# Set-up DMA order: table zeroing spread out and paced on the sync queue, bias placement moved to the scalar queue

A Trainium2 kernel in raw Bass, reviewed for correctness before it was run.

## The reference

~~~python
import numpy as np
import jax
import jax.numpy as jnp
def _softmax(x, axis=-1):
    return jax.nn.softmax(x, axis=axis)
def _gelu(x):
    return jax.nn.gelu(x, approximate=True)
def _silu(x):
    return jax.nn.silu(x)
def _sigmoid(x):
    return jax.nn.sigmoid(x)
def _layernorm(x, axis=-1, eps=1e-05):
    m = jnp.mean(x, axis=axis, keepdims=True)
    v = jnp.var(x, axis=axis, keepdims=True)
    return (x - m) / jnp.sqrt(v + eps)
def _scatter_add(tgt, idx, src, axis=0):
    return tgt.at[idx].add(src)
def _segment_sum(src, seg, n):
    return jax.ops.segment_sum(src, seg, n)
kernel_name = 'mk_gnn_resnorm_d1_gnn_r32_957e03'
def setup_inputs(seed: int=0):
    np.random.seed(seed)
    _w = jnp.asarray
    def _rec_inputs():
        import jax
        import jax.numpy as jnp
        _gk = jax.random.key(seed)
        x = -0.000202 + 1 * jax.random.normal(jax.random.fold_in(_gk, 1), (50000, 128), jnp.float32)
        src = jax.random.randint(jax.random.fold_in(_gk, 2), (50000,), 0, 50000, jnp.int32)
        dst = jnp.minimum((50000 * jax.random.uniform(jax.random.fold_in(_gk, 3), (50000,)) ** 2.0).astype(jnp.int32), 49999)
        _o = jnp.argsort(dst, stable=True)
        src = src[_o]
        dst = dst[_o]
        edge_weight = jax.random.uniform(jax.random.fold_in(_gk, 12), (50000,), jnp.float32, 0.0, 0.999998)
        return (x, src, dst, edge_weight)
    x, src, dst, edge_weight = _rec_inputs()
    def _L0_gnn_setup():
        import jax, jax.numpy as jnp
        import numpy as np
        N, E, H = (50000, 25000, 128)
        LN_EPS = 1e-05
        def layer_norm(x, gamma, beta):
            mu = jnp.mean(x, axis=-1, keepdims=True)
            var = jnp.mean((x - mu) ** 2, axis=-1, keepdims=True)
            return (x - mu) * jax.lax.rsqrt(var + LN_EPS) * gamma + beta
        key = jax.random.key(seed)
        ks = jax.random.split(key, 8)
        sc = 1.0 / np.sqrt(2 * H)
        return {'x': jax.random.normal(ks[0], (N, H), dtype=jnp.float32), 'edge_index': jax.random.randint(ks[1], (2, E), 0, N, dtype=jnp.int64), 'edge_weights': jax.random.uniform(ks[2], (E,), dtype=jnp.float32), 'msg_w': jax.random.normal(ks[3], (2 * H, H), dtype=jnp.float32) * sc, 'msg_b': jnp.zeros((H,), jnp.float32), 'msg_g': jnp.ones((H,), jnp.float32), 'msg_beta': jnp.zeros((H,), jnp.float32), 'upd_w': jax.random.normal(ks[4], (2 * H, H), dtype=jnp.float32) * sc, 'upd_b': jnp.zeros((H,), jnp.float32), 'upd_g': jnp.ones((H,), jnp.float32), 'upd_beta': jnp.zeros((H,), jnp.float32), 'gate_w': jax.random.normal(ks[5], (H, 1), dtype=jnp.float32) / np.sqrt(H), 'gate_b': jnp.zeros((1,), jnp.float32)}
    _L0_gnn_all = _L0_gnn_setup()
    _L0_gnn_in = {k: v for k, v in _L0_gnn_all.items() if k in ('msg_w', 'msg_b', 'msg_g', 'msg_beta', 'upd_w', 'upd_b', 'upd_g', 'upd_beta', 'gate_w', 'gate_b')}
    del _L0_gnn_all
    return {'x': x, 'src': src, 'dst': dst, 'edge_weight': edge_weight, 'L0_gnn_msg_w': _L0_gnn_in['msg_w'], 'L0_gnn_msg_b': _L0_gnn_in['msg_b'], 'L0_gnn_msg_g': _L0_gnn_in['msg_g'], 'L0_gnn_msg_beta': _L0_gnn_in['msg_beta'], 'L0_gnn_upd_w': _L0_gnn_in['upd_w'], 'L0_gnn_upd_b': _L0_gnn_in['upd_b'], 'L0_gnn_upd_g': _L0_gnn_in['upd_g'], 'L0_gnn_upd_beta': _L0_gnn_in['upd_beta'], 'L0_gnn_gate_w': _L0_gnn_in['gate_w'], 'L0_gnn_gate_b': _L0_gnn_in['gate_b']}
def reference(x, src, dst, edge_weight, L0_gnn_msg_w, L0_gnn_msg_b, L0_gnn_msg_g, L0_gnn_msg_beta, L0_gnn_upd_w, L0_gnn_upd_b, L0_gnn_upd_g, L0_gnn_upd_beta, L0_gnn_gate_w, L0_gnn_gate_b):
    import jax
    import jax.numpy as jnp
    def _L0_gnn_ref(x, edge_index, edge_weights, msg_w, msg_b, msg_g, msg_beta, upd_w, upd_b, upd_g, upd_beta, gate_w, gate_b):
        import jax, jax.numpy as jnp
        import numpy as np
        N, E, H = (50000, 25000, 128)
        LN_EPS = 1e-05
        def layer_norm(x, gamma, beta):
            mu = jnp.mean(x, axis=-1, keepdims=True)
            var = jnp.mean((x - mu) ** 2, axis=-1, keepdims=True)
            return (x - mu) * jax.lax.rsqrt(var + LN_EPS) * gamma + beta
        num_nodes = x.shape[0]
        src, dst = (edge_index[0], edge_index[1])
        em = jnp.concatenate([x[src], x[dst]], axis=-1)
        em = jax.nn.relu(layer_norm(em @ msg_w + msg_b, msg_g, msg_beta))
        em = em * edge_weights[:, None]
        msgs = jax.ops.segment_sum(em, dst, num_segments=num_nodes)
        counts = jax.ops.segment_sum(jnp.ones((src.shape[0], 1), x.dtype), dst, num_segments=num_nodes)
        valid = (counts > 0).astype(x.dtype)
        messages = msgs / (counts + 1e-08) * valid
        gate = jax.nn.sigmoid(x @ gate_w + gate_b)
        combined = jnp.concatenate([x, messages], axis=-1)
        h_new = jax.nn.relu(layer_norm(combined @ upd_w + upd_b, upd_g, upd_beta))
        return gate * h_new + (1.0 - gate) * x
    edge_index = jnp.stack([src, dst])
    x = _layernorm(x + _L0_gnn_ref(x, edge_index, edge_weight, L0_gnn_msg_w, L0_gnn_msg_b, L0_gnn_msg_g, L0_gnn_msg_beta, L0_gnn_upd_w, L0_gnn_upd_b, L0_gnn_upd_g, L0_gnn_upd_beta, L0_gnn_gate_w, L0_gnn_gate_b), axis=-1)
    return x
_drawn_inputs = setup_inputs
def setup_inputs(seed=0):
    import zlib
    import numpy as np
    out = dict(_drawn_inputs(seed))
    spreads = {'L0_gnn_msg_b': (0.0, 0.8),
     'L0_gnn_msg_g': (1.0, 0.6),
     'L0_gnn_msg_beta': (0.0, 0.8),
     'L0_gnn_upd_b': (0.0, 0.1),
     'L0_gnn_upd_g': (1.0, 0.2),
     'L0_gnn_upd_beta': (0.0, 0.297)}
    factors = {}
    for name, (base, spread) in spreads.items():
        noise = np.random.default_rng([zlib.crc32(name.encode()), seed]).standard_normal(out[name].shape)
        drawn = base * np.exp(spread * noise) if base else spread * noise
        out[name] = jnp.asarray(drawn.astype(out[name].dtype))
    for name, factor in factors.items():
        out[name] = (out[name] * factor).astype(out[name].dtype)
    return out
~~~

## The kernel before

This version passed the check below.

Parts that the change does not touch are left out, as marked.

~~~python
import numpy as np
import concourse.bass as bass
from concourse import mybir
from contextlib import ExitStack
P = 128
F32 = mybir.dt.float32
BF16 = mybir.dt.bfloat16
I32 = mybir.dt.int32
ALU = mybir.AluOpType
ACT = mybir.ActivationFunctionType
AX = mybir.AxisListType
EPS = 1e-5
COUNT_EPS = 1e-8
def build(nc, x, src, dst, edge_w, msg_w, msg_b, msg_g, msg_beta, upd_w, upd_b, upd_g, upd_beta, gate_w, gate_b, out):
    N, H = x.shape
    E = src.shape[0]
    assert H == P
    BODY = 8
    PAIRS = BODY // 2
    BODIES = -(-E // (P * BODY))
    TILES = BODIES * BODY
    BE = P * BODY
    REST = E - (BODIES - 1) * BE
    LAG = 7
    ROW = H + 1
    SPACE = P * TILES
    TROWS = SPACE + BE
    assert SPACE >= N + P and 0 < REST <= BE and BE == 1024
    LATER = 1.0 / 1024
    ZC = 16
    ZROWS = TROWS // (P * ZC)
    assert ZROWS * P * ZC == TROWS
    GT = 8
    GN = GT * P
    GROUPS = -(-N // GN)
    assert GROUPS == BODIES
    UT = 2
    UNITS = PAIRS * GROUPS
    DELAY = 2 * PAIRS
    PEELED = 5
    XRING = 8
    DEPTH = 9
    table = nc.dram_tensor("table", [TROWS, ROW], F32).ap()
    ctx = ExitStack()
    with ctx:
        def sb(name, shape, dt=F32):
            return ctx.enter_context(nc.sbuf_tensor(name, shape, dt))
        def sem(name):
            return ctx.enter_context(nc.semaphore(name))
        ident = sb("ident", [P, P])
        order = sb("order", [P, P])
        ones3 = sb("ones3", [3, P], BF16)
        zeros = sb("zeros", [P, ZROWS * ROW])
        eps_c = sb("eps_c", [P, 1])
        zero_c = sb("zero_c", [P, 1])
# ... lines 56 to 69 left out
        bias_u = sb("bias_u", [1, 2 * H])
        part_m = sb("part_m", [1, 3, 2 * H], BF16)
        part_u = sb("part_u", [1, 3, 2 * H], BF16)
        bias3_m = sb("bias3_m", [3, 2 * H], BF16)
        bias3_u = sb("bias3_u", [3, 2 * H], BF16)
        src_raw = sb("src_raw", [BODIES, BE], I32)
        dst_raw = sb("dst_raw", [BODIES, BE], I32)
# ... lines 77 to 92 left out
        rows = sb("rows", [P, BODY, 2, H])
        xT = sb("xT", [P, 2, 4 * P])
        same = sb("same", [P, 4, P])
        dup = sb("dup", [P, BODY])
        pick = sb("pick", [P, BODY])
        scat_i = sb("scat_i", [P, BODY], I32)
        sumsq = sb("sumsq", [P, BODY])
        std = sb("std", [P, BODY])
        rstd = sb("rstd", [P, BODY])
        junk = sb("junk", [P, 2, P])
        z = sb("z", [P, 4, P])
        em = sb("em", [P, 4, P])
        stage = sb("stage", [P, BODY, ROW])
        x_early = sb("x_early", [P, 2, GT, H])
        dot_junk = sb("dot_junk", [P, GT, H])
        dots = sb("dots", [P, 2, GT])
        gates = sb("gates", [P, GROUPS * GT])
        xg = sb("xg", [P, XRING, UT, H])
        tg = sb("tg", [P, XRING, UT, ROW])
        cnt = sb("cnt", [P, 4, 3, UT])
        mg = sb("mg", [P, 4, UT, H])
        nT = sb("nT", [P, 2, 2 * UT, P])
        hg = sb("hg", [P, 4, UT, H])
        yg = sb("yg", [P, 4, UT, H])
        og = sb("og", [P, 4, UT, H])
        nsq = sb("nsq", [P, UT, H])
        ss_u = sb("ss_u", [P, 4, UT])
        std_u = sb("std_u", [P, 4, UT])
        rstd_u = sb("rstd_u", [P, 4, UT])
        gate = sb("gate", [P, 2, GT])
        keep = sb("keep", [P, 2, GT])
        stats = sb("stats", [P, 2, UT, 6])
        mv = sb("mv", [P, 4, UT, 2])
        std_o = sb("std_o", [P, 4, UT])
        rstd_o = sb("rstd_o", [P, 4, UT])
        psum = ctx.enter_context(nc.psum_tensor("psum", [P, 8, 512], F32))
        bank = [psum[:, i, :] for i in range(8)]
        XTb, Yb, Db, Ab = bank[0:4]
        XTn, Yn = bank[4:6], bank[6:8]
        loaded_idx = sem("loaded_idx")
        loaded_w = sem("loaded_w")
        filled = sem("filled")
        setup_step = sem("setup_step")
        zeroed = sem("zeroed")
        consts = sem("consts")
        setup = sem("setup")
        parts_ready = sem("parts_ready")
        bias_placed = sem("bias_placed")
        idx_staged = sem("idx_staged")
        key_staged = sem("key_staged")
        gathered = [sem(f"gathered{u}") for u in range(BODY)]
        transposed = sem("transposed")
        xT_ready = sem("xT_ready")
        y_ready = sem("y_ready")
        squared = sem("squared")
        std_ready = sem("std_ready")
        same_made = sem("same_made")
        picked = sem("picked")
        scat_ready = sem("scat_ready")
        rstd_made = sem("rstd_made")
        z_made = sem("z_made")
        em_made = sem("em_made")
        summed = sem("summed")
        staged = sem("staged")
        scattered = sem("scattered")
        raw_f = sem("raw_f")
        turned = sem("turned")
        tabled = sem("tabled")
        redo_ready = sem("redo_ready")
        redo_summed = sem("redo_summed")
        early_loaded = [sem(f"early_loaded{i}") for i in range(2)]
        padded = sem("padded")
        dots_made = sem("dots_made")
        gates_made = sem("gates_made")
        unit_loaded = [sem(f"unit_loaded{i}") for i in range(XRING)]
        cnt_step = sem("cnt_step")
        scale_ready = sem("scale_ready")
        mean_made = sem("mean_made")
        n_transposed = sem("n_transposed")
        n_xT = sem("n_xT")
        n_y = sem("n_y")
        n_squared = sem("n_squared")
        n_std = sem("n_std")
        n_rstd = sem("n_rstd")
        n_gate = sem("n_gate")
        n_z = sem("n_z")
        n_h = sem("n_h")
        n_sum = sem("n_sum")
        n_stats = sem("n_stats")
        n_mv = sem("n_mv")
        o_std = sem("o_std")
        o_rstd = sem("o_rstd")
        o_done = sem("o_done")
        stored = [sem(f"stored{i}") for i in range(4)]
        block = ctx.enter_context(nc.Block())
        def await_next(eng, sem, count, due, by):
            if isinstance(count, int):
                eng.wait_ge(sem, count)
            else:
                eng.wait_ge(sem, due)
                eng.reg_add(due, due, by)
        def bodies(eng, body, turn=None):
            for i in range(PEELED):
                body(i, i % 2)
            with eng.Fori(0, (BODIES - PEELED) // 2) as h:
                body(2 * h + PEELED, 1)
                body(2 * h + (PEELED + 1), 0)
        def tail(turn):
            for j in range(PAIRS * BODIES - DELAY, UNITS + DEPTH):
                turn(j, j % XRING)
        def once_more(eng, unit, prepare=None, finish=None):
            eng.wait_ge(redo_ready, 4)
            flag = eng.value_load(redo[0:1, 0:1])
            with eng.If(flag > 0):
                if prepare:
                    prepare()
                with eng.Fori(0, GROUPS // 2) as h:
                    for a in range(2):
                        for k in range(PAIRS):
                            s = (PAIRS * (GROUPS + a) + k) % XRING
                            unit(2 * PAIRS * h + (UNITS + PAIRS * a + k), s, 2 * h + a)
                for k in range(PAIRS):
                    unit(2 * UNITS - PAIRS + k, (2 * UNITS - PAIRS + k) % XRING, GROUPS - 1)
                if finish:
                    finish()
        def there(n):
            return not isinstance(n, int) or 0 <= n < UNITS
        def reused(n, ring):
            return not isinstance(n, int) or n >= ring
        def filled_to(n, slot, ring, by):
            return by // ring * (n - slot) + by
        def unit_rows(a, base, kk):
            return a[bass.ds(base, GN), :].rearrange("(p c h) n -> p c (h n)", c=PAIRS, h=UT)[:, kk, :]
        @block.sync
        def _(sp):
            sp.wait_ge(padded, 2)
            for t, a in ((src_raw, src), (dst_raw, dst)):
                sp.dma_start(t[0:BODIES - 1, :], a[0:E - REST].rearrange("(b e) -> b e", e=BE)).then_inc(loaded_idx, 16)
                sp.dma_start(t[BODIES - 1:BODIES, 0:REST], a[E - REST:E].rearrange("(b e) -> b e", b=1)).then_inc(loaded_idx, 16)
            sp.wait_ge(padded, 3)
            sp.dma_start(raw3[0:BODIES - 1, 2, :], edge_w[0:E - REST].rearrange("(b e) -> b e", e=BE)).then_inc(loaded_idx, 16)
            sp.dma_start(raw3[BODIES - 1:BODIES, 2, 0:REST], edge_w[E - REST:E].rearrange("(b e) -> b e", b=1)).then_inc(loaded_idx, 16)
            sp.wait_ge(filled, 1)
            zview = table.rearrange("(p c r) n -> p c (r n)", c=ZC, r=ZROWS)
            for c in range(ZC):
                sp.dma_start(zview[:, c, :], zeros[:, :]).then_inc(zeroed, 16)
            sp.wait_ge(parts_ready, 6)
            for j in range(3):
                sp.dma_start(bias3_m[j:j + 1, :], part_m[:, j, :]).then_inc(bias_placed, 16)
                sp.dma_start(bias3_u[j:j + 1, :], part_u[:, j, :]).then_inc(bias_placed, 16)
            def base_of(m):
                if isinstance(m, int):
                    return max(N - GN * (m + 1), 0)
                return sp.snap(m * -GN + (N - GN))
            def load_early(m, a, base):
                if not isinstance(m, int) or m >= 2:
                    sp.wait_ge(dots_made, GT * (m - 1))
                sp.dma_start(x_early[:, a, :, :].rearrange("p t n -> p (t n)"),
                             x[bass.ds(base, GN), :].rearrange("(p t) n -> p (t n)", t=GT)).then_inc(early_loaded[a], 16)
            def load(n, q, table_base, base, scattered_to=None):
                if reused(n, XRING):
                    used = n - 7 if isinstance(n, int) else sp.snap(n - 7)
                if q % PAIRS == 0 and scattered_to is not None:
                    sp.wait_ge(scattered, scattered_to)
                if reused(n, XRING):
                    sp.wait_ge(n_sum, used)
                sp.dma_start(tg[:, q, :, :].rearrange("p t n -> p (t n)"), unit_rows(table, table_base, q % PAIRS)).then_inc(unit_loaded[q], 16)
                sp.dma_start(xg[:, q, :, :].rearrange("p t n -> p (t n)"), unit_rows(x, base, q % PAIRS)).then_inc(unit_loaded[q], 16)
            def last_stores(n):
                for c in range(n - 4, n):
                    sp.wait_ge(stored[c % 4], filled_to(c, c % 4, 4, 16))
            def store(n, q, last, base):
                sp.wait_ge(o_done, n + 1)
                if last and q % PAIRS == 0:
                    last_stores(n)
                sp.dma_start(unit_rows(out, base, q % PAIRS),
                             og[:, q % 4, :, :].rearrange("p t n -> p (t n)")).then_inc(stored[q % 4], 16)
            def turn(j, q, i, bases):
                if there(j):
                    if q % PAIRS == 0 and not (isinstance(j, int) and j in (0, UNITS - PAIRS)):
                        sp.reg_sub(table_row, table_row, table_step)
                    last = isinstance(j, int) and j >= UNITS - PAIRS
                    load(j, q, table_last if last else sp.snap(table_row), bases[0], 16 * BODY * (i - 1))
                if there(j - 9):
                    back = 5 if q % PAIRS == 0 else 4
                    store(j - 9, (q - 9) % XRING, isinstance(i, int) and i - back == GROUPS - 1, bases[back - 3])
            load_early(0, 0, base_of(0))
            load_early(1, 1, base_of(1))
            sp.wait_ge(redo_ready, 4)
            table_row = sp.alloc_register("table_row")
            sp.reg_mov(table_row, sp.value_load(redo[0:1, 1:2], min_val=0, max_val=SPACE))
            table_step = sp.value_load(redo[0:1, 2:3], min_val=0, max_val=GN)
            table_last = sp.value_load(redo[0:1, 3:4], min_val=0, max_val=SPACE)
            def body(i, a):
                bases = base_of(i - 2), base_of(i - 4), base_of(i - 5), base_of(i + 1)
                for k in range(PAIRS):
                    turn(PAIRS * i + (k - DELAY), (PAIRS * a + k) % XRING, i, bases)
                    if k == 0 and (not isinstance(i, int) or 1 <= i < GROUPS - 1):
                        load_early(i + 1, 1 - a, bases[3])
            for i in range(PEELED):
                body(i, i % 2)
            with sp.Fori(0, (BODIES - PEELED) // 2 - 1) as h:
                body(2 * h + PEELED, 1)
                body(2 * h + (PEELED + 1), 0)
            for i in range(BODIES - 2, BODIES):
                body(i, i % 2)
            tail(lambda j, q: turn(j, q, j // PAIRS + 2, (base_of(j // PAIRS), base_of(j // PAIRS - 2), base_of(j // PAIRS - 3))))
            last_stores(UNITS)
            def unit(n, q, m):
                if q % PAIRS == 0:
                    again[0] = base_of(m)
                load(n, q, again[0], again[0])
                store(n, q, isinstance(m, int), again[0])
            again = [None]
            once_more(sp, unit, finish=lambda: last_stores(2 * UNITS))
        @block.gpsimd
        def _(pool):
            slot_used = pool.alloc_register("slot_used")
            before = pool.alloc_register("before")
            pool.reg_mov(slot_used, BODY * PEELED - BODY + 1)
            pool.reg_mov(before, 16 * (BODY * PEELED - LAG))
            nc.gpsimd.memset(src_raw[:, :], 0).then_inc(padded, 1)
            nc.gpsimd.memset(dst_raw[:, :], N + P - 1).then_inc(padded, 1)
            nc.gpsimd.memset(raw3[:, 2, :], 0.0).then_inc(padded, 1)
            nc.gpsimd.memset(reverse[:, :], 0.0).then_inc(consts, 1)
            nc.gpsimd.memset(ident[:, :], 0.0).then_inc(consts, 1)
            nc.gpsimd.memset(order[:, :], 1.0).then_inc(consts, 1)
            pool.wait_ge(consts, 3)
            nc.gpsimd.affine_select(out=reverse[:, :], in_=reverse[:, :], compare_op=ALU.not_equal, fill=1.0,
                                    base=1 - BODIES, pattern=[[1, BODIES]], channel_multiplier=1).then_inc(consts, 1)
            nc.gpsimd.affine_select(out=ident[:, :], in_=ident[:, :], compare_op=ALU.not_equal, fill=1.0,
                                    base=0, pattern=[[-1, P]], channel_multiplier=1).then_inc(consts, 1)
            nc.gpsimd.affine_select(out=order[:, :], in_=order[:, :], compare_op=ALU.is_ge, fill=LATER,
                                    base=0, pattern=[[1, P]], channel_multiplier=-1).then_inc(consts, 1)
            nc.gpsimd.iota(spare_row[:, :], pattern=[[0, 1]], base=N, channel_multiplier=1,
                           allow_small_or_imprecise_dtypes=True).then_inc(consts, 1)
            nc.gpsimd.iota(bound_t[:, :].rearrange("p (m u) -> p m u", u=BODY), pattern=[[-GN, BODIES], [0, BODY]],
                           base=N, channel_multiplier=0, allow_small_or_imprecise_dtypes=True).then_inc(consts, 1)
            def gather(i, u):
                first = isinstance(i, int) and i == 0
                if u % 4 == 0:
                    pool.wait_ge(idx_staged, 2 * i + (u // 4 + 1))
                if not first:
                    await_next(pool, transposed, BODY * i + (u - BODY + 1), slot_used, 1)
                for j, idx in ((0, src_i), (1, dst_i)):
                    nc.gpsimd.indirect_dma_start(
                        rows[:, u, j, :], None, x, bass.IndirectOffsetOnAxis(ap=idx[:, u:u + 1], axis=0)
                    ).then_inc(gathered[u], 16)
            def scatter(i, u):
                pool.wait_ge(staged, PAIRS * i + (u // 2 + 1))
                pool.wait_ge(scat_ready, 2 * (PAIRS * i + (u // 2 + 1)))
                if isinstance(i, int) and i == 0 and u == 0:
                    pool.wait_ge(zeroed, 16 * ZC)
                else:
                    await_next(pool, scattered, 16 * (BODY * i + u), before, 16)
                nc.gpsimd.indirect_dma_start(
                    table, bass.IndirectOffsetOnAxis(ap=scat_i[:, u:u + 1], axis=0), stage[:, u, :], None,
                    compute_op=ALU.add).then_inc(scattered, 16)
            def body(i, a):
                for u in range(BODY):
                    if u >= LAG:
                        scatter(i, u - LAG)
                    elif not isinstance(i, int) or i > 0:
                        scatter(i - 1, u - LAG + BODY)
                    gather(i, u)
            bodies(pool, body)
            for u in range(BODY - LAG, BODY):
                scatter(BODIES - 1, u)
        @block.tensor
        def _(pe):
            pe.wait_ge(consts, 4)
            for c, b in ((1, XTb), (0, Yb), (2, Db)):
                if c == 2:
                    pe.wait_ge(loaded_idx, 96)
                else:
                    pe.wait_ge(raw_f, 2 - c)
                for u in range(BODY):
                    last = nc.tensor.matmul(b[:, u * BODIES:(u + 1) * BODIES], raw3[:, c, u * P:(u + 1) * P],
                                            reverse[:, :], start=True, stop=True)
                last.then_inc(turned, 1)
            pe.wait_ge(setup, 1)
            nc.tensor.matmul(Ab[0:1, 2 * P:2 * P + 1], worst[:, 1:2], ones_c[:, :], start=True, stop=True).then_inc(redo_summed, 1)
            pe.wait_ge(consts, 8)
            pe.wait_ge(bias_placed, 96)
            pe.wait_ge(tabled, 3)
            def transposes(i, k, a):
                s = PAIRS * i + k
                first = isinstance(s, int) and s == 0
                if k == 0:
                    pe.wait_ge(key_staged, i + 1)
                if not first:
                    pe.wait_ge(same_made, 2 * s)
                for h in range(2):
                    u = 2 * k + h
                    nc.tensor.transpose(Db[:, h * P:(h + 1) * P], key_s[:, a, u:u + 1].broadcast_to([P, P]), ident[:, :])
                if not first:
                    pe.wait_ge(xT_ready, s)
                for h in range(2):
                    u = 2 * k + h
                    pe.wait_ge(gathered[u], 32 * i + 32)
                    for j in range(2):
                        last = nc.tensor.transpose(XTb[:, (2 * h + j) * P:(2 * h + j + 1) * P], rows[:, u, j, :], ident[:, :])
                    last.then_inc(transposed, 1)
            def products(i, k):
                s = PAIRS * i + k
                b = k % 2
                pe.wait_ge(xT_ready, s + 1)
                if not (isinstance(s, int) and s == 0):
                    pe.wait_ge(z_made, 2 * s)
                for h in range(2):
                    o = Yb[:, h * 2 * H:(h + 1) * 2 * H]
                    nc.tensor.matmul(o, ones3[:, :], bias3_m[:, :], start=True, stop=False)
                    nc.tensor.matmul(o, xT[:, b, 2 * h * P:(2 * h + 1) * P], msg_wg[:, 0, :], start=False, stop=False)
                    last = nc.tensor.matmul(o, xT[:, b, (2 * h + 1) * P:(2 * h + 2) * P], msg_wg[:, 1, :], start=False, stop=True)
                last.then_inc(y_ready, 1)
            def sums(s, b):
                pe.wait_ge(em_made, 2 * s + 2)
                if not isinstance(s, int) or s >= 1:
                    pe.wait_ge(staged, s)
                for h in range(2):
                    q = 2 * b + h
                    last = nc.tensor.matmul(Ab[:, h * P:(h + 1) * P], same[:, q, :], em[:, q, :], start=True, stop=True)
                last.then_inc(summed, 1)
            def unit_transposes(n, q):
                pe.wait_ge(unit_loaded[q], filled_to(n, q, XRING, 32))
                pe.wait_ge(mean_made, n + 1)
                if reused(n, 2):
                    pe.wait_ge(n_xT, n - 1)
                for t in range(UT):
                    nc.tensor.transpose(XTn[q % 2][:, 2 * t * P:(2 * t + 1) * P], xg[:, q, t, :], ident[:, :])
                    last = nc.tensor.transpose(XTn[q % 2][:, (2 * t + 1) * P:(2 * t + 2) * P], mg[:, q % 4, t, :], ident[:, :])
                last.then_inc(n_transposed, 1)
            def unit_products(n, q):
                pe.wait_ge(n_xT, n + 1)
                if reused(n, 2):
                    pe.wait_ge(n_z, n - 1)
                for t in range(UT):
                    o = Yn[q % 2][:, t * 2 * H:(t + 1) * 2 * H]
                    nc.tensor.matmul(o, ones3[:, :], bias3_u[:, :], start=True, stop=False)
                    nc.tensor.matmul(o, nT[:, q % 2, 2 * t, :], upd_wg[:, 0, :], start=False, stop=False)
                    last = nc.tensor.matmul(o, nT[:, q % 2, 2 * t + 1, :], upd_wg[:, 1, :], start=False, stop=True)
                last.then_inc(n_y, 1)
            def body(i, a):
                for k in range(PAIRS):
                    n = PAIRS * i + (k - DELAY - 3)
                    q = (PAIRS * a + k - 3) % XRING
                    transposes(i, k, a)
                    if there(n):
                        unit_transposes(n, q)
                    if not (isinstance(i, int) and i == 0 and k == 0):
                        sums(PAIRS * i + (k - 1), (k - 1) % 2)
                    products(i, k)
                    if there(n):
                        unit_products(n, q)
            bodies(pe, body)
            sums(PAIRS * BODIES - 1, 1)
            def unit(n, q, m=None):
                unit_transposes(n, q)
                unit_products(n, q)
            def turn(j, q):
                if there(j - 3):
                    unit(j - 3, (q - 3) % XRING)
            tail(turn)
            once_more(pe, unit)
        @block.scalar
        def _(act):
            act.dma_start(msg_raw[:, :, :], msg_w.rearrange("(a p) n -> p a n", p=P)).then_inc(loaded_w, 16)
            act.dma_start(upd_raw[:, :, :], upd_w.rearrange("(a p) n -> p a n", p=P)).then_inc(loaded_w, 16)
            act.dma_start(gate_w_b[:, :], gate_w.rearrange("n a -> a n").broadcast_to([P, H])).then_inc(loaded_w, 16)
            for j, (g, b) in enumerate(((msg_g, msg_beta), (upd_g, upd_beta))):
                act.dma_start(gains[:, j, :], g.rearrange("(a n) -> a n", a=1).broadcast_to([P, H])).then_inc(loaded_w, 16)
                act.dma_start(betas[:, j, :], b.rearrange("(a n) -> a n", a=1).broadcast_to([P, H])).then_inc(loaded_w, 16)
            act.dma_start(bias_raw[:, 0, :], msg_b.rearrange("(a n) -> a n", a=1)).then_inc(loaded_w, 16)
            act.dma_start(bias_raw[:, 1, :], upd_b.rearrange("(a n) -> a n", a=1)).then_inc(loaded_w, 16)
            act.dma_start(gate_b_b[:, :], gate_b.rearrange("(a n) -> a n", a=1).broadcast_to([P, 1])).then_inc(loaded_w, 16)
            act.wait_ge(setup, 1)
            def evacuate(i, k):
                s = PAIRS * i + k
                act.wait_ge(transposed, 2 * s + 2)
                if not isinstance(s, int) or s >= 2:
                    act.wait_ge(y_ready, s - 1)
                nc.scalar.activation(xT[:, k % 2, :], XTb[:, :], ACT.Copy).then_inc(xT_ready, 1)
            def variances(i, k):
                s = PAIRS * i + k
                act.wait_ge(y_ready, s + 1)
                if not isinstance(s, int) or s >= 1:
                    act.wait_ge(squared, 2 * s)
                for h in range(2):
                    u = 2 * k + h
                    nc.scalar.activation(junk[:, h, :], Yb[:, h * 2 * H:h * 2 * H + H], ACT.Square,
                                         accum_out=sumsq[:, u:u + 1]).then_inc(squared, 1)
                act.wait_ge(squared, 2 * s + 2)
                nc.scalar.activation(std[:, 2 * k:2 * k + 2], sumsq[:, 2 * k:2 * k + 2], ACT.Sqrt, bias=eps_c[:, :],
                                     scale=1.0 / H).then_inc(std_ready, 1)
            def sums(s, k):
                act.wait_ge(summed, s + 1)
                if not isinstance(s, int) or s >= PAIRS:
                    act.wait_ge(scattered, 32 * s + 16 * (2 - BODY))
                nc.scalar.activation(stage[:, 2 * k:2 * k + 2, 0:H], Ab[:, 0:2 * P].rearrange("p (h n) -> p h n", h=2),
                                     ACT.Copy).then_inc(staged, 1)
            def make_gates(m, a):
                act.wait_ge(dots_made, GT * m + GT)
                nc.scalar.activation(gates[:, bass.ds(GT * m, GT)], dots[:, a, :], ACT.Sigmoid,
                                     bias=gate_b_b[:, :]).then_inc(gates_made, 1)
            def evacuate_unit(n, q):
                act.wait_ge(n_transposed, n + 1)
                if reused(n, 2):
                    act.wait_ge(n_y, n - 1)
                nc.scalar.activation(nT[:, q % 2, :, :].rearrange("p t n -> p (t n)"), XTn[q % 2][:, :], ACT.Copy).then_inc(n_xT, 1)
            def variances_unit(n, q):
                act.wait_ge(n_y, n + 1)
                if reused(n, 4):
                    act.wait_ge(n_std, n - 3)
                if reused(n, 1):
                    act.wait_ge(n_squared, UT * n)
                for t in range(UT):
                    nc.scalar.activation(nsq[:, t, :], Yn[q % 2][:, 2 * t * H:2 * t * H + H], ACT.Square,
                                         accum_out=ss_u[:, q % 4, t:t + 1]).then_inc(n_squared, 1)
                act.wait_ge(n_squared, UT * n + UT)
                if reused(n, 4):
                    act.wait_ge(n_rstd, n - 3)
                nc.scalar.activation(std_u[:, q % 4, :], ss_u[:, q % 4, :], ACT.Sqrt, scale=1.0 / H, bias=eps_c[:, :]).then_inc(n_std, 1)
            def gated(n, q, m):
                act.wait_ge(n_z, n + 1)
                act.wait_ge(n_gate, 2 * m + 2)
                for t in range(UT):
                    c = UT * (q % PAIRS) + t
                    last = nc.scalar.activation(hg[:, q % 4, t, :], hg[:, q % 4, t, :], ACT.Relu,
                                                scale=gate[:, q // PAIRS, c:c + 1])
                last.then_inc(n_h, 1)
            def std_out(n, q):
                act.wait_ge(n_mv, n + 1)
                if reused(n, 4):
                    act.wait_ge(o_rstd, n - 3)
                nc.scalar.activation(std_o[:, q % 4, :], mv[:, q % 4, :, 1], ACT.Sqrt, bias=eps_c[:, :]).then_inc(o_std, 1)
            def body(i, a):
                for k in range(PAIRS):
                    j = PAIRS * i + (k - DELAY)
                    q = PAIRS * a + k
                    evacuate(i, k)
                    if there(j - 5):
                        gated(j - 5, (q - 5) % XRING, i - 4 if k == 0 else i - 3)
                    if k == 1 and not (isinstance(i, int) and i == 0):
                        make_gates(i - 1, 1 - a)
                    if there(j - 3):
                        evacuate_unit(j - 3, (q - 3) % XRING)
                    if not (isinstance(i, int) and i == 0 and k == 0):
                        sums(PAIRS * i + (k - 1), (k - 1) % PAIRS)
                    variances(i, k)
                    if there(j - 7):
                        std_out(j - 7, (q - 7) % XRING)
                    if there(j - 3):
                        variances_unit(j - 3, (q - 3) % XRING)
            bodies(act, body)
            sums(PAIRS * BODIES - 1, PAIRS - 1)
            make_gates(GROUPS - 1, (GROUPS - 1) % 2)
            def turn(j, q):
                if there(j - 5):
                    gated(j - 5, (q - 5) % XRING, (j - 5) // PAIRS)
                if there(j - 7):
                    std_out(j - 7, (q - 7) % XRING)
                if there(j - 3):
                    evacuate_unit(j - 3, (q - 3) % XRING)
                    variances_unit(j - 3, (q - 3) % XRING)
            tail(turn)
            def unit(n, q, m):
                evacuate_unit(n, q)
                variances_unit(n, q)
                gated(n, q, m + GROUPS)
                std_out(n, q)
            once_more(act, unit)
        @block.vector
        def _(dve):
            stats_made = dve.alloc_register("stats_made")
            dve.reg_mov(stats_made, PAIRS * PEELED - DELAY - 6 + 1)
            done = [0]
            step = setup_step
            def link(ins):
                done[0] += 1
                ins.then_inc(step, 1)
                dve.wait_ge(step, done[0])
            nc.vector.memset(zeros[:, :], 0.0).then_inc(filled, 1)
            link(nc.vector.memset(ones3[:, :], 1.0))
            link(nc.vector.memset(ones_c[:, :], 1.0))
            link(nc.vector.memset(eps_c[:, :], EPS))
            dve.wait_ge(loaded_idx, 96)
            nc.vector.tensor_copy(raw3[:, 1, :], dst_raw[:, :]).then_inc(raw_f, 1)
            nc.vector.tensor_copy(raw3[:, 0, :], src_raw[:, :]).then_inc(raw_f, 1)
            dve.wait_ge(consts, 8)
            def tiles_in_order(b):
                return b[:, 0:TILES].rearrange("p (u m) -> p m u", u=BODY)
            def whole(t):
                return t[:, 0:TILES].rearrange("p (m u) -> p m u", u=BODY)
            for t in (dgat_t, src_t, key_t, w_t, above_t):
                link(nc.vector.memset(t[:, TILES:], 0))
            dve.wait_ge(turned, 1)
            nc.vector.tensor_copy(whole(key_t), tiles_in_order(XTb)).then_inc(tabled, 1)
            dve.wait_ge(tabled, 1)
            link(nc.vector.tensor_scalar(dgat_t[:, 0:TILES], key_t[:, 0:TILES], float(N - 1), None, ALU.min))
            dve.wait_ge(turned, 2)
            nc.vector.tensor_copy(whole(src_t), tiles_in_order(Yb)).then_inc(tabled, 1)
            dve.wait_ge(tabled, 2)
            def stage_idx(i, h):
                lo = BODY * i + 4 * h
                nc.vector.tensor_copy(src_i[:, 4 * h:4 * h + 4], src_t[:, bass.ds(lo, 4)])
                nc.vector.tensor_copy(dst_i[:, 4 * h:4 * h + 4], dgat_t[:, bass.ds(lo, 4)]).then_inc(idx_staged, 1)
            stage_idx(0, 0)
            stage_idx(0, 1)
            dve.wait_ge(turned, 3)
            nc.vector.tensor_copy(whole(w_t), tiles_in_order(Db)).then_inc(tabled, 1)
            link(nc.vector.tensor_scalar(above_t[:, 0:TILES], key_t[:, 0:TILES], spare_row[:, :], None, ALU.subtract))
# ... lines 604 to 620 left out
            made = 0
            for row, parts in ((bias_m, part_m), (bias_u, part_u)):
                for j in range(3):
                    made = made + 1
                    nc.vector.tensor_copy(parts[:, j, :], row[:, :]).then_inc(parts_ready, 1)
                    dve.wait_ge(parts_ready, made)
                    link(nc.vector.tensor_tensor(row[:, :], row[:, :], parts[:, j, :], ALU.subtract))
            nc.vector.memset(zero_c[:, :], 0.0).then_inc(setup, 1)
# ... lines 629 to 830 left out
_INS = ["x", "src", "dst", "edge_weight", "L0_gnn_msg_w", "L0_gnn_msg_b", "L0_gnn_msg_g", "L0_gnn_msg_beta",
        "L0_gnn_upd_w", "L0_gnn_upd_b", "L0_gnn_upd_g", "L0_gnn_upd_beta", "L0_gnn_gate_w", "L0_gnn_gate_b"]
def kernel(**inputs):
# ... lines 834 to 839 left out
    for name in _INS:
        a = _np.ascontiguousarray(inputs[name])
        arrays[f"in_{name}_dram"] = a
        args.append(nc.dram_tensor(f"in_{name}_dram", a.shape, _mybir.dt.from_np(a.dtype), kind="ExternalInput").ap())
    args.append(nc.dram_tensor("out_0_dram", inputs["x"].shape, _mybir.dt.float32, kind="ExternalOutput").ap())
# ... lines 845 to 848 left out
~~~

## The change

The change shortens the set-up phase of the fused GNN layer. The first chunk of the scatter table is zeroed as soon as the zero tile is filled. The index loads and the first early load of `x` then go ahead of the other fifteen chunks, and those chunks are paced so that about two are in flight and bulk zero traffic does not crowd out the small set-up loads. The six small bias-part copies move to the scalar engine's DMA queue, where they no longer stand behind the zero fill.

~~~diff
--- before.py
+++ after.py
@@ -224,23 +224,22 @@
         def unit_rows(a, base, kk):
             return a[bass.ds(base, GN), :].rearrange("(p c h) n -> p c (h n)", c=PAIRS, h=UT)[:, kk, :]
         @block.sync
         def _(sp):
+            zview = table.rearrange("(p c r) n -> p c (r n)", c=ZC, r=ZROWS)
+            def zero(c):
+                if c >= 2:
+                    sp.wait_ge(zeroed, 16 * (c - 1))
+                sp.dma_start(zview[:, c, :], zeros[:, :]).then_inc(zeroed, 16)
+            sp.wait_ge(filled, 1)
+            zero(0)
             sp.wait_ge(padded, 2)
             for t, a in ((src_raw, src), (dst_raw, dst)):
                 sp.dma_start(t[0:BODIES - 1, :], a[0:E - REST].rearrange("(b e) -> b e", e=BE)).then_inc(loaded_idx, 16)
                 sp.dma_start(t[BODIES - 1:BODIES, 0:REST], a[E - REST:E].rearrange("(b e) -> b e", b=1)).then_inc(loaded_idx, 16)
             sp.wait_ge(padded, 3)
             sp.dma_start(raw3[0:BODIES - 1, 2, :], edge_w[0:E - REST].rearrange("(b e) -> b e", e=BE)).then_inc(loaded_idx, 16)
             sp.dma_start(raw3[BODIES - 1:BODIES, 2, 0:REST], edge_w[E - REST:E].rearrange("(b e) -> b e", b=1)).then_inc(loaded_idx, 16)
-            sp.wait_ge(filled, 1)
-            zview = table.rearrange("(p c r) n -> p c (r n)", c=ZC, r=ZROWS)
-            for c in range(ZC):
-                sp.dma_start(zview[:, c, :], zeros[:, :]).then_inc(zeroed, 16)
-            sp.wait_ge(parts_ready, 6)
-            for j in range(3):
-                sp.dma_start(bias3_m[j:j + 1, :], part_m[:, j, :]).then_inc(bias_placed, 16)
-                sp.dma_start(bias3_u[j:j + 1, :], part_u[:, j, :]).then_inc(bias_placed, 16)
             def base_of(m):
                 if isinstance(m, int):
                     return max(N - GN * (m + 1), 0)
                 return sp.snap(m * -GN + (N - GN))
@@ -276,8 +275,10 @@
                 if there(j - 9):
                     back = 5 if q % PAIRS == 0 else 4
                     store(j - 9, (q - 9) % XRING, isinstance(i, int) and i - back == GROUPS - 1, bases[back - 3])
             load_early(0, 0, base_of(0))
+            for c in range(1, ZC):
+                zero(c)
             load_early(1, 1, base_of(1))
             sp.wait_ge(redo_ready, 4)
             table_row = sp.alloc_register("table_row")
             sp.reg_mov(table_row, sp.value_load(redo[0:1, 1:2], min_val=0, max_val=SPACE))
@@ -464,8 +465,12 @@
                 act.dma_start(betas[:, j, :], b.rearrange("(a n) -> a n", a=1).broadcast_to([P, H])).then_inc(loaded_w, 16)
             act.dma_start(bias_raw[:, 0, :], msg_b.rearrange("(a n) -> a n", a=1)).then_inc(loaded_w, 16)
             act.dma_start(bias_raw[:, 1, :], upd_b.rearrange("(a n) -> a n", a=1)).then_inc(loaded_w, 16)
             act.dma_start(gate_b_b[:, :], gate_b.rearrange("(a n) -> a n", a=1).broadcast_to([P, 1])).then_inc(loaded_w, 16)
+            act.wait_ge(parts_ready, 6)
+            for j in range(3):
+                act.dma_start(bias3_m[j:j + 1, :], part_m[:, j, :]).then_inc(bias_placed, 16)
+                act.dma_start(bias3_u[j:j + 1, :], part_u[:, j, :]).then_inc(bias_placed, 16)
             act.wait_ge(setup, 1)
             def evacuate(i, k):
                 s = PAIRS * i + k
                 act.wait_ge(transposed, 2 * s + 2)
~~~

## The check

The check is the build for the chip, then a run in the instruction-level simulator with its race detector on. The run must end, and the outputs must be finite and agree with the reference within bounds. The ways it can end:

A. it passes
B. a data race: two accesses to the same memory (SBUF, PSUM or DRAM) that nothing orders, a PSUM bank conflict among them
C. a semaphore race: a wait that different increments can meet, or an increment or clear that is not ordered with a wait and can change what the wait sees
D. deadlock or hang: instructions wait on each other for ever, whether the build finds the cycle, the simulator stops, or the run times out
E. NaN or inf turns up in an output or on the way
F. wrong values: finite, but they differ from the reference by more than the check allows
G. a read of memory that was never written or still holds another tile's data, or an access out of bounds
H. the build refuses the kernel: no space, an operand or instruction that the hardware rules do not allow, or a check of the builder such as low-precision accumulation
I. the chip stops the program with an error

## The review, before the run

**Sizes.** E = 50000 and BE = 1024 give BODIES = 49 and TILES = 392. SPACE is 50176, TROWS is 51200 and ZROWS is 25. The sixteen chunks still cover the whole table, each exactly once. `zview` is the old view moved up, and `zero` takes its own `c`, so no Python name is clobbered.

**`zeros` and `filled`.** DVE writes `zeros` in its first compute instruction. `sp.wait_ge(filled, 1)` precedes `zero(0)` and, in program order, every other chunk. This is safe.

**Table: zeroing against scatter and load.** The first scatter waits `pool.wait_ge(zeroed, 16 * ZC)`, which is 256, the sum of all increments. That wait can only be met when all sixteen chunks have landed. Table loads on SP follow through `scattered`, at 16 * BODY * (i - 1) with i at least 2. This is unchanged and safe.

**Bias placement.** Six copies still give `bias_placed` 6 × 16 = 96, which PE waits for in full. `act.wait_ge(parts_ready, 6)` is the total of the DVE increments, so every `part_m` and `part_u` row has been written. ACT now waits for `parts_ready` before `setup`. DVE increments `setup` after the parts, and ACT issues no compute before `setup` in either version, so no cycle arises. All ACT loads on `loaded_w` are issued before the new wait.

**Early loads.** `load_early(0, 0)` and `load_early(1, 1)` are first fills of their halves on separate semaphores. Losing the SP wait on `parts_ready` removes no order they need in the code shown. The second load comes later but depends only on SP's own DMAs finishing. No deadlock is visible.

**Index loads.** They still follow `padded` 2 and 3. `loaded_idx` is waited for at 96, the total of six DMAs.

**`zeroed` as a pacing semaphore.** This deserves the least trust:

`if c >= 2: sp.wait_ge(zeroed, 16 * (c - 1))`

When `zero(2)` reaches its wait for 16, chunks 0 and 1 have both been issued with `.then_inc(zeroed, 16)`. Nothing waited for chunk 0 before chunk 1 was issued, so 32 increments are outstanding against a threshold of 16. The wait can be met by chunk 0, by chunk 1, or by part of each.

At c = 3 the wait is for 32 with 48 outstanding. At c = 15 it is for 224 with 240 outstanding. Fourteen waits have this shape, each with one DMA's worth of surplus increments.

Sharing the SP queue does not repair this. The Trainium skill's page "DMA: Bandwidth & Descriptors" says that completion is not FIFO per issuing engine, and that two DMAs in flight on one semaphore can fill each other's count.

Chunk 0 was issued well before chunk 1, with six index loads and an early load between them. That makes it likely to finish first, but it is not an order. From c = 3 on, the two chunks are nearly adjacent.

No data depends on these waits, because they only pace the issue. Values would therefore be right and no memory race follows. A detector that checks semaphores themselves would still see a wait whose meeting increment is undetermined.

The rest of the visible kernel avoids this pattern. `scattered` is serialised by waiting for the full count before each scatter. `unit_loaded` has eight semaphores, `stored` four, `early_loaded` two and `gathered` eight. Before the change, `zeroed` was waited for only at its total.

The suspicion would close only if the detector treated DMAs of one queue as completing in order. No line of the code shows that.

**Numerics, PSUM, layouts.** The change touches none of them. The copies keep the same shapes and dtypes, and ACT may issue plain DMAs.

Chances: A 27%, B 3%, C 64%, D 2%, E 0.5%, F 1%, G 1%, H 1%, I 0.5%.

Forecast: C

## The result

The version failed with a semaphore race.

~~~text
SemaphoreRace: SP (I-65) waits for semaphore $104 zeroed >= 16, which can be met by SP (I-53) (incremented it to 16) and also by SP (I-63) (incremented it to 32): on hardware the wait may pass after either.
~~~

## The repair

A later version passed the same check. Against the failing version:

~~~diff
--- before.py
+++ after.py
@@ -127,19 +127,18 @@
         rstd_o = sb("rstd_o", [P, 4, UT])
         psum = ctx.enter_context(nc.psum_tensor("psum", [P, 8, 512], F32))
         bank = [psum[:, i, :] for i in range(8)]
         XTb, Yb, Db, Ab = bank[0:4]
         XTn, Yn = bank[4:6], bank[6:8]
         loaded_idx = sem("loaded_idx")
         loaded_w = sem("loaded_w")
         filled = sem("filled")
         setup_step = sem("setup_step")
-        zeroed = sem("zeroed")
         consts = sem("consts")
         setup = sem("setup")
         parts_ready = sem("parts_ready")
         bias_placed = sem("bias_placed")
         idx_staged = sem("idx_staged")
         key_staged = sem("key_staged")
         gathered = [sem(f"gathered{u}") for u in range(BODY)]
         transposed = sem("transposed")
         xT_ready = sem("xT_ready")
@@ -149,18 +148,19 @@
         same_made = sem("same_made")
         picked = sem("picked")
         scat_ready = sem("scat_ready")
         rstd_made = sem("rstd_made")
         z_made = sem("z_made")
         em_made = sem("em_made")
         summed = sem("summed")
         staged = sem("staged")
         scattered = sem("scattered")
+        zeroed = [sem(f"zeroed{i}") for i in range(2)]
         raw_f = sem("raw_f")
         turned = sem("turned")
         tabled = sem("tabled")
         redo_ready = sem("redo_ready")
         redo_summed = sem("redo_summed")
         early_loaded = [sem(f"early_loaded{i}") for i in range(2)]
         padded = sem("padded")
         dots_made = sem("dots_made")
         gates_made = sem("gates_made")
@@ -222,20 +222,20 @@
         def filled_to(n, slot, ring, by):
             return by // ring * (n - slot) + by
         def unit_rows(a, base, kk):
             return a[bass.ds(base, GN), :].rearrange("(p c h) n -> p c (h n)", c=PAIRS, h=UT)[:, kk, :]
         @block.sync
         def _(sp):
             zview = table.rearrange("(p c r) n -> p c (r n)", c=ZC, r=ZROWS)
             def zero(c):
                 if c >= 2:
-                    sp.wait_ge(zeroed, 16 * (c - 1))
-                sp.dma_start(zview[:, c, :], zeros[:, :]).then_inc(zeroed, 16)
+                    sp.wait_ge(zeroed[c % 2], 16 * (c // 2))
+                sp.dma_start(zview[:, c, :], zeros[:, :]).then_inc(zeroed[c % 2], 16)
             sp.wait_ge(filled, 1)
             zero(0)
             sp.wait_ge(padded, 2)
             for t, a in ((src_raw, src), (dst_raw, dst)):
                 sp.dma_start(t[0:BODIES - 1, :], a[0:E - REST].rearrange("(b e) -> b e", e=BE)).then_inc(loaded_idx, 16)
                 sp.dma_start(t[BODIES - 1:BODIES, 0:REST], a[E - REST:E].rearrange("(b e) -> b e", b=1)).then_inc(loaded_idx, 16)
             sp.wait_ge(padded, 3)
             sp.dma_start(raw3[0:BODIES - 1, 2, :], edge_w[0:E - REST].rearrange("(b e) -> b e", e=BE)).then_inc(loaded_idx, 16)
             sp.dma_start(raw3[BODIES - 1:BODIES, 2, 0:REST], edge_w[E - REST:E].rearrange("(b e) -> b e", b=1)).then_inc(loaded_idx, 16)
@@ -337,19 +337,20 @@
                     await_next(pool, transposed, BODY * i + (u - BODY + 1), slot_used, 1)
                 for j, idx in ((0, src_i), (1, dst_i)):
                     nc.gpsimd.indirect_dma_start(
                         rows[:, u, j, :], None, x, bass.IndirectOffsetOnAxis(ap=idx[:, u:u + 1], axis=0)
                     ).then_inc(gathered[u], 16)
             def scatter(i, u):
                 pool.wait_ge(staged, PAIRS * i + (u // 2 + 1))
                 pool.wait_ge(scat_ready, 2 * (PAIRS * i + (u // 2 + 1)))
                 if isinstance(i, int) and i == 0 and u == 0:
-                    pool.wait_ge(zeroed, 16 * ZC)
+                    for z in zeroed:
+                        pool.wait_ge(z, 16 * ZC // 2)
                 else:
                     await_next(pool, scattered, 16 * (BODY * i + u), before, 16)
                 nc.gpsimd.indirect_dma_start(
                     table, bass.IndirectOffsetOnAxis(ap=scat_i[:, u:u + 1], axis=0), stage[:, u, :], None,
                     compute_op=ALU.add).then_inc(scattered, 16)
             def body(i, a):
                 for u in range(BODY):
                     if u >= LAG:
                         scatter(i, u - LAG)
~~~

## Which parts matter

Each of these was run through the same check:

- the repair without its part at lines 136 to 136 (from `zeroed = sem("zeroed")`) of the failing version: passed the check

## Why

**The fault.** It lies in the two lines of `zero`:

`sp.wait_ge(zeroed, 16 * (c - 1))`
`sp.dma_start(zview[:, c, :], zeros[:, :]).then_inc(zeroed, 16)`

All sixteen chunk DMAs add 16 to one semaphore. When SP reaches the wait of chunk c, chunks 0 to c - 1 have been issued, so increments worth 16c are due, but the wait asks for 16(c - 1). The wait is always one DMA short of what has been issued, so it does not say which DMA has finished.

**The message, counted out.** `zero(0)` and `zero(1)` have no wait of their own on `zeroed`, since the condition is `c >= 2`. A threshold of 16 occurs only at c = 2, because c = 3 waits for 32, c = 15 for 224 and the first scatter for 256.

The two DMAs on `zeroed` issued before that wait are `zero(0)` and `zero(1)`, with the six loads on `loaded_idx` and `load_early(0, 0)` between them. They are the tool's I-53 and I-63, which brought the count to 16 and to 32 in the simulated run. I-65 belongs to the pacing wait of `zero(2)`.

Nothing waited for chunk 0 before chunk 1 was issued, so both could be in flight at that wait. In the simulated run chunk 0's increment came first. The tool objects because no line of the code makes that so.

The thirteen waits for c = 3 to 15 have the same arithmetic: 16(c - 1) asked for, 16c due. The tool printed only the first.

**The repair.** It replaces the single semaphore by a list, `zeroed = [sem(f"zeroed{i}") for i in range(2)]`, and chunk c uses entry c % 2 for both its wait and its increment.

The threshold becomes `16 * (c // 2)`. Before chunk c, exactly c // 2 chunks of the same parity have been issued. At c = 2 that is chunk 0, with 16 due and 16 awaited. At c = 15 it is chunks 1, 3, 5, 7, 9, 11 and 13, with 112 due and 112 awaited.

Each wait therefore asks for everything issued on its semaphore. Each chunk is issued only after its predecessor of the same parity has been waited for in full, so one DMA at most is in flight per semaphore. The pacing stays at two chunks in flight. This is a cure: each wait now names a definite completion.

The scatter must follow the new structure. `for z in zeroed:` with `pool.wait_ge(z, 16 * ZC // 2)` waits for 128 on each entry, which is eight chunks of 16. Together the two waits still cover all sixteen chunks before the first scatter.

**What has no part in it.** Deleting the old `zeroed = sem("zeroed")` is tidying. The run that kept that line passed, since the later list rebinds the name before any use. The move of the bias copies to the scalar queue and the reordering of the early loads remain unchanged in the passing version, so they are not at fault.

**What is not settled.** The list, the two lines in `zero` and the scatter's wait were not run apart. They depend on each other through the type of `zeroed`. Removing the pacing wait and keeping one semaphore awaited only at 256, as the version before the change did, should also pass. That is not run in the new order of DMAs.

## On a chip

The ambiguity is real on the chip: the Trainium skill's page "DMA: Bandwidth & Descriptors" says completion is not FIFO per issuing engine and that two DMAs in flight on one semaphore can fill each other's count. By the code it should do no harm to values, because the chunks are disjoint, `zeros` stays as filled as far as the lines shown go, and the first scatter waits for the full 256; only the pacing becomes inexact. No chip run is shown.

## The review in hindsight

The review forecast C and was right. The deciding step compared due increments with the threshold at c = 2: "so 32 increments are outstanding against a threshold of 16". The tool names the same pair, counts of 16 and 32.

Two further steps held it together. It refused to take the likely finish order of chunks 0 and 1 for an order, and it separated the semaphore question from the data by noting that the scatter waits for the total. That kept it from choosing B or F.

It also compared the pattern with `stored`, `early_loaded` and the other semaphores split by slot. That is the form the repair took.

No real flaw shows in the forecast. The 27% left for a pass rested on whether the detector takes one queue's DMAs as completing in order. The result answers that for these two SP DMAs: it does not.

## What to carry to other kernels

When a wait is added to pace DMAs that share a semaphore, compare its threshold with the sum of all increments issued before it. If the sum is larger, and the DMAs that make up the threshold were not all waited for before any further one was issued (as the scatters on `scattered` are here), several DMAs can meet the wait, even on one queue and even when no data depends on it. A semaphore that was safe when awaited only at its total can become a race once an intermediate value is awaited. One way to keep up to n DMAs in flight, which passed here for n = 2, is n semaphores in rotation, with a wait for everything issued on a semaphore before the next DMA is issued on it; check too that whatever needs the data of all the DMAs waits on all n semaphores.
